# Third-from-last quarter's final output moved from VectorE to ScalarE and GpSimd, with its store and bank-release semaphores

A Trainium2 kernel in raw Bass, reviewed for correctness before it was run.

## The reference

~~~python
import numpy as np
import jax
import jax.numpy as jnp
def _softmax(x, axis=-1):
    return jax.nn.softmax(x, axis=axis)
def _gelu(x):
    return jax.nn.gelu(x, approximate=True)
def _silu(x):
    return jax.nn.silu(x)
def _sigmoid(x):
    return jax.nn.sigmoid(x)
def _layernorm(x, axis=-1, eps=1e-05):
    m = jnp.mean(x, axis=axis, keepdims=True)
    v = jnp.var(x, axis=axis, keepdims=True)
    return (x - m) / jnp.sqrt(v + eps)
def _scatter_add(tgt, idx, src, axis=0):
    return tgt.at[idx].add(src)
def _segment_sum(src, seg, n):
    return jax.ops.segment_sum(src, seg, n)
kernel_name = 'mk_adaln_ffn_d1_seqx_r8_5de5d0'
def setup_inputs(seed: int=0):
    np.random.seed(seed)
    _w = jnp.asarray
    def _rec_inputs():
        import jax
        import jax.numpy as jnp
        _rk = jax.random.key(seed)
        x = 7.22e-05 + 1 * jax.random.normal(jax.random.fold_in(_rk, 1), (32, 32, 256), jnp.float32)
        _lenS = 32 - jax.random.randint(jax.random.fold_in(_rk, 7), (32,), 0, max(1, 32 // 4) + 1, jnp.int32)
        _lenS2 = 32 - jax.random.randint(jax.random.fold_in(_rk, 8), (32,), 0, max(1, 32 // 4) + 1, jnp.int32)
        cond_2048 = 0.0061147 + 1.02565 * jax.random.normal(jax.random.fold_in(_rk, 11), (32, 256), jnp.float32)
        return (x, cond_2048)
    x, cond_2048 = _rec_inputs()
    def _L0_cond_setup():
        import jax, jax.numpy as jnp
        import numpy as np
        DIM = 256
        H = 16
        DH = 128
        INNER = H * DH
        MLP = 4 * DIM
        B, T = (2, 256)
        EPS = 1e-06
        def _ln(x):
            mu = jnp.mean(x, axis=-1, keepdims=True)
            var = jnp.var(x, axis=-1, keepdims=True)
            return (x - mu) * jax.lax.rsqrt(var + EPS)
        key = jax.random.key(seed)
        ks = jax.random.split(key, 12)
        s = 0.02
        return {'x': jax.random.normal(ks[0], (B, T, DIM), jnp.float32), 'timestep_embed': jax.random.normal(ks[1], (B, DIM), jnp.float32), 'ada_w': jax.random.normal(ks[2], (DIM, 6 * DIM), jnp.float32) * s, 'ada_b': jnp.zeros((6 * DIM,), jnp.float32), 'qkv_w': jax.random.normal(ks[3], (DIM, 3 * INNER), jnp.float32) * s, 'qkv_b': jnp.zeros((3 * INNER,), jnp.float32), 'out_w': jax.random.normal(ks[4], (INNER, DIM), jnp.float32) * s, 'out_b': jnp.zeros((DIM,), jnp.float32), 'ffn_w1': jax.random.normal(ks[5], (DIM, MLP), jnp.float32) * s, 'ffn_b1': jnp.zeros((MLP,), jnp.float32), 'ffn_w2': jax.random.normal(ks[6], (MLP, DIM), jnp.float32) * s, 'ffn_b2': jnp.zeros((DIM,), jnp.float32)}
    _L0_cond_all = _L0_cond_setup()
    _L0_cond_in = {k: v for k, v in _L0_cond_all.items() if k in ('ada_w', 'ada_b', 'qkv_w', 'qkv_b', 'out_w', 'out_b', 'ffn_w1', 'ffn_b1', 'ffn_w2', 'ffn_b2')}
    del _L0_cond_all
    def _L0_ffn_setup():
        import jax, jax.numpy as jnp
        import numpy as np
        EPS = 1e-08
        def _rmsnorm(x, g):
            return g * (x * jax.lax.rsqrt(jnp.mean(x * x, axis=-1, keepdims=True) + EPS))
        def _act_quant(x):
            scale = 127.0 / jnp.clip(jnp.max(jnp.abs(x), axis=-1, keepdims=True), 0.0001, None)
            y = jnp.clip(jnp.round(x * scale), -128, 127) / scale
            return x + jax.lax.stop_gradient(y - x)
        def _ternary_quant(w):
            s = jnp.mean(jnp.abs(w))
            wq = jnp.round(jnp.tanh(w / (s + EPS))) * jnp.arctanh(s)
            return w + jax.lax.stop_gradient(wq - w)
        def _linear_bit(x, w, g):
            xq = _act_quant(_rmsnorm(x, g))
            wq = _ternary_quant(w)
            return jnp.einsum('bsd,od->bso', xq, wq)
        key = jax.random.key(seed)
        k = jax.random.split(key, 4)
        B, S, D, H = (4, 256, 256, 1024)
        std_up = float(np.sqrt(2.0 / (D + H)))
        std_dn = float(np.sqrt(2.0 / (H + D)))
        return {'x': jax.random.normal(k[0], (B, S, D), dtype=jnp.float32), 'w1': jax.random.normal(k[1], (H, D), dtype=jnp.float32) * std_up, 'g1': jnp.ones((D,), dtype=jnp.float32), 'w2': jax.random.normal(k[2], (H, D), dtype=jnp.float32) * std_up, 'g2': jnp.ones((D,), dtype=jnp.float32), 'w3': jax.random.normal(k[3], (D, H), dtype=jnp.float32) * std_dn, 'g3': jnp.ones((H,), dtype=jnp.float32)}
    _L0_ffn_all = _L0_ffn_setup()
    _L0_ffn_in = {k: v for k, v in _L0_ffn_all.items() if k in ('w1', 'g1', 'w2', 'g2', 'w3', 'g3')}
    del _L0_ffn_all
    return {'x': x, 'cond_2048': cond_2048, 'L0_cond_ada_w': _L0_cond_in['ada_w'], 'L0_cond_ada_b': _L0_cond_in['ada_b'], 'L0_cond_qkv_w': _L0_cond_in['qkv_w'], 'L0_cond_qkv_b': _L0_cond_in['qkv_b'], 'L0_cond_out_w': _L0_cond_in['out_w'], 'L0_cond_out_b': _L0_cond_in['out_b'], 'L0_cond_ffn_w1': _L0_cond_in['ffn_w1'], 'L0_cond_ffn_b1': _L0_cond_in['ffn_b1'], 'L0_cond_ffn_w2': _L0_cond_in['ffn_w2'], 'L0_cond_ffn_b2': _L0_cond_in['ffn_b2'], 'L0_ffn_w1': _L0_ffn_in['w1'], 'L0_ffn_g1': _L0_ffn_in['g1'], 'L0_ffn_w2': _L0_ffn_in['w2'], 'L0_ffn_g2': _L0_ffn_in['g2'], 'L0_ffn_w3': _L0_ffn_in['w3'], 'L0_ffn_g3': _L0_ffn_in['g3']}
def reference(x, cond_2048, L0_cond_ada_w, L0_cond_ada_b, L0_cond_qkv_w, L0_cond_qkv_b, L0_cond_out_w, L0_cond_out_b, L0_cond_ffn_w1, L0_cond_ffn_b1, L0_cond_ffn_w2, L0_cond_ffn_b2, L0_ffn_w1, L0_ffn_g1, L0_ffn_w2, L0_ffn_g2, L0_ffn_w3, L0_ffn_g3):
    import jax
    import jax.numpy as jnp
    def _L0_cond_ref(x, timestep_embed, ada_w, ada_b, qkv_w, qkv_b, out_w, out_b, ffn_w1, ffn_b1, ffn_w2, ffn_b2):
        import jax, jax.numpy as jnp
        import numpy as np
        DIM = 256
        H = 16
        DH = 128
        INNER = H * DH
        MLP = 4 * DIM
        B, T = (2, 256)
        EPS = 1e-06
        def _ln(x):
            mu = jnp.mean(x, axis=-1, keepdims=True)
            var = jnp.var(x, axis=-1, keepdims=True)
            return (x - mu) * jax.lax.rsqrt(var + EPS)
        Bc, Tc, D = x.shape
        ada = (timestep_embed @ ada_w + ada_b)[:, None, :]
        shift1, scale1, gate1, shift2, scale2, gate2 = jnp.split(ada, 6, axis=-1)
        x1 = _ln(x) * (1.0 + scale1) + shift1
        qkv = (x1 @ qkv_w + qkv_b).reshape(Bc, Tc, 3, H, DH)
        q, k, v = (qkv[:, :, 0], qkv[:, :, 1], qkv[:, :, 2])
        scale = DH ** (-0.5)
        attn = jnp.einsum('bthd,bshd->bhts', q, k) * scale
        attn = jax.nn.softmax(attn, axis=-1)
        attn_out = jnp.einsum('bhts,bshd->bthd', attn, v).reshape(Bc, Tc, INNER)
        attn_out = attn_out @ out_w + out_b
        x = x + gate1 * attn_out
        x2 = _ln(x) * (1.0 + scale2) + shift2
        h = jax.nn.gelu(x2 @ ffn_w1 + ffn_b1, approximate=False)
        x = x + gate2 * (h @ ffn_w2 + ffn_b2)
        return x
    def _L0_ffn_ref(x, w1, g1, w2, g2, w3, g3):
        import jax, jax.numpy as jnp
        import numpy as np
        EPS = 1e-08
        def _rmsnorm(x, g):
            return g * (x * jax.lax.rsqrt(jnp.mean(x * x, axis=-1, keepdims=True) + EPS))
        def _act_quant(x):
            scale = 127.0 / jnp.clip(jnp.max(jnp.abs(x), axis=-1, keepdims=True), 0.0001, None)
            y = jnp.clip(jnp.round(x * scale), -128, 127) / scale
            return x + jax.lax.stop_gradient(y - x)
        def _ternary_quant(w):
            s = jnp.mean(jnp.abs(w))
            wq = jnp.round(jnp.tanh(w / (s + EPS))) * jnp.arctanh(s)
            return w + jax.lax.stop_gradient(wq - w)
        def _linear_bit(x, w, g):
            xq = _act_quant(_rmsnorm(x, g))
            wq = _ternary_quant(w)
            return jnp.einsum('bsd,od->bso', xq, wq)
        swish = jax.nn.silu(_linear_bit(x, w1, g1))
        x_v = _linear_bit(x, w2, g2)
        h = swish * x_v
        return _linear_bit(h, w3, g3)
    x = x + _L0_ffn_ref(_L0_cond_ref(x, cond_2048, L0_cond_ada_w, L0_cond_ada_b, L0_cond_qkv_w, L0_cond_qkv_b, L0_cond_out_w, L0_cond_out_b, L0_cond_ffn_w1, L0_cond_ffn_b1, L0_cond_ffn_w2, L0_cond_ffn_b2), L0_ffn_w1, L0_ffn_g1, L0_ffn_w2, L0_ffn_g2, L0_ffn_w3, L0_ffn_g3)
    return x
_drawn_inputs = setup_inputs
def setup_inputs(seed=0):
    import zlib
    import numpy as np
    out = dict(_drawn_inputs(seed))
    spreads = {'L0_cond_ada_b': (0.0, 0.1),
     'L0_cond_qkv_b': (0.0, 0.1),
     'L0_cond_out_b': (0.0, 0.1),
     'L0_cond_ffn_b1': (0.0, 0.31),
     'L0_cond_ffn_b2': (0.0, 0.1),
     'L0_ffn_g1': (1.0, 0.2),
     'L0_ffn_g2': (1.0, 0.2),
     'L0_ffn_g3': (1.0, 0.2)}
    factors = {}
    for name, (base, spread) in spreads.items():
        noise = np.random.default_rng([zlib.crc32(name.encode()), seed]).standard_normal(out[name].shape)
        drawn = base * np.exp(spread * noise) if base else spread * noise
        out[name] = jnp.asarray(drawn.astype(out[name].dtype))
    for name, factor in factors.items():
        out[name] = (out[name] * factor).astype(out[name].dtype)
    return out
~~~

## The kernel before

This version passed the check below.

Parts that the change does not touch are left out, as marked.

~~~python
from contextlib import ExitStack
import concourse.bass as bass
from concourse import mybir
F32 = mybir.dt.float32
F32R = mybir.dt.float32r
BF16 = mybir.dt.bfloat16
F16 = mybir.dt.float16
FP8 = mybir.dt.float8e4
ALU = mybir.AluOpType
ACT = mybir.ActivationFunctionType
AX = mybir.AxisListType
P = 128
LN_EPS = 1e-6
RMS_EPS = 1e-8
QUANT_FLOOR = 1e-4
QUANT_CAP = 127.0 / QUANT_FLOOR
ROWS = 1.5 * 2.0 ** 10
ROUND = 1.5 * 2.0 ** 23 + 0x6600
ATANH_HALF = 0.5493061443340549
TERN_ORDER = (2, 0, 1)
SIZE = {F32: 4, F32R: 4, BF16: 2, F16: 2, FP8: 1}
class Count:
# ... lines 23 to 42 left out
def adaln_bitffn(nc, x, cond, ada_w, ada_b, qkv_w, qkv_b, out_w, out_b, ffn_w1, ffn_b1, ffn_w2, ffn_b2,
                 w1, g1, w2, g2, w3, g3, out):
    NB, TB, D = x.shape
    T = NB * TB
    NT = T // P
    KD = D // P
    INNER = out_w.shape[0]
    DH = P
    H = INNER // DH
    HG = 4
    NG = H // HG
    GC = HG * DH
    MLP = ffn_w1.shape[1]
    MT = MLP // P
    BPT = P // TB
    SM_SCALE = float(DH) ** -0.5
    QT = 2 * P
    NQ = T // QT
    QB = QT // TB
    NPROJ = HG + 2
    ADA_COPIES = 4
    HALVES = 2
    HW = GC // HALVES
    MC = MLP // 2
    HALF = 2 * NQ
    NU = 2 * HALF
    assert NG == 4 and NQ == 4 and KD == 2
    TERN_UNITS = (3, 5, 6)
# ... lines 71 to 83 left out
    gate_rows_d = nc.dram_tensor("gate_rows_scratch", (NB, 2 * D), F32, kind="Internal").ap()
# ... lines 85 to 87 left out
    with ExitStack() as ctx:
        floor = Floor(nc)
        sb, at = floor.new, floor.at
        def sem(name):
            return ctx.enter_context(nc.semaphore(name))
# ... lines 93 to 96 left out
        NBIAS = 6 * KD + 3 * H + MT
# ... lines 98 to 104 left out
        CH = 2 * KD * HW
        VW = KD * GC
        SLOT = HALVES * CH
        WO = SLOT + VW
# ... lines 109 to 211 left out
        proj_banks, att_banks, wide_banks = [ctx.enter_context(nc.psum_tensor(name, [P, 2, 512], F32))
                                             for name in ("proj_banks", "att_banks", "wide_banks")]
        proj_bank, att_bank, wide_bank = [[pair[:, i, :] for i in range(2)] for pair in (proj_banks, att_banks, wide_banks)]
        out_bank, turn_bank = [ctx.enter_context(nc.psum_tensor(name, [P, 512], F32)) for name in ("out_bank", "turn_bank")]
# ... lines 216 to 223 left out
        END_Z = [(b, t, c) for b in (NQ - 2, NQ - 1) for t in range(2) for c in range(2)]
# ... lines 225 to 321 left out
        sq_ready = sem("sq_ready")
        ms_ready = sem("ms_ready")
        rms_ready = sem("rms_ready")
        q_scaled = sem("q_scaled")
        q_rounded = sem("q_rounded")
        q_rounded_act = sem("q_rounded_act")
        deq_made = sem("deq_made")
        q_turned = sem("q_turned")
        q_kept = sem("q_kept")
        z_mm = sem("z_mm")
        silu_done = sem("silu_done")
        h_ready = sem("h_ready")
        hsq_ready = sem("hsq_ready")
        hms_ready = sem("hms_ready")
        hrms_ready = sem("hrms_ready")
        h_weighted = sem("h_weighted")
        hq_scaled = sem("hq_scaled")
        hq_rounded = sem("hq_rounded")
        hdeq_made = sem("hdeq_made")
        late_rounded = sem("late_rounded")
        hq_turned = sem("hq_turned")
        hq_kept = sem("hq_kept")
        last_mm = sem("last_mm")
        half_turned = sem("half_turned")
        half_kept = sem("half_kept")
        half_kept_dve = sem("half_kept_dve")
        table_loaded = sem("table_loaded")
        out_ready = sem("out_ready")
        out_sent = sem("out_sent")
        qkw_in = [sem(f"qkw_in{c}") for c in range(HALVES)]
        ada1_in = [sem(f"ada1_in{i}") for i in range(2)]
        x_in = [sem(f"x_in{i}") for i in range(NQ)]
        x_again = [sem(f"x_again{i}") for i in range(NQ)]
        bv_in = [sem(f"bv_in{s}") for s in range(2)]
        tern_in = [sem(f"tern_in{i}") for i in range(3)]
        block = ctx.enter_context(nc.Block())
        @block.sync
        def _(sp):
            def load_qk(g, c):
                for s in range(2):
                    c0 = s * INNER + g * GC + c * HW
                    sp.dma_start(stage[:, c * CH + s * KD * HW:c * CH + (s + 1) * KD * HW].rearrange(
                        "p (k c) -> p k c", k=KD), qkvw_d[:, :, c0:c0 + HW]).then_inc(qkw_in[c], 16)
            def load_v(g):
                c0 = 2 * INNER + g * GC
                sp.dma_start(stage[:, SLOT:WO].rearrange("p (k c) -> p k c", k=KD),
                             qkvw_d[:, :, c0:c0 + GC]).then_inc(vw_in, 16)
            def load_wo(g):
                sp.dma_start(wo_stage, wo_d[:, g * HG:(g + 1) * HG, :]).then_inc(wo_in, 16)
            def load_bv(g):
                c0 = 2 * INNER + g * GC
                sp.dma_start(bv_row[:, g % 2, :], row(qkv_b[c0:c0 + GC])).then_inc(bv_in[g % 2], 16)
            def qk_split(g, c):
                sp.wait_ge(qk_hi, HALVES * g + c + 1)
                sp.wait_ge(qk_lo, HALVES * g + c + 1)
# ... lines 377 to 387 left out
            def load_x(Q, done):
                sp.dma_start(xin[:, 2 * Q:2 * Q + 2, :], x_d[:, 2 * Q:2 * Q + 2, :]).then_inc(done, 16)
            sp.dma_start(cond_rows, cond).then_inc(cond_in, 16)
            for i in (1, 0):
# ... lines 392 to 434 left out
            load_v(2)
            load_wo(2)
            sp.wait_ge(tern_ready, 2)
            sp.dma_start(f2_stage, ffn2_d).then_inc(f2_in, 16)
            sp.wait_ge(gate1_read, 2)
            load_gate(gate1, 0, 2, gate1_in)
            sp.wait_ge(x_turned, NQ)
            load_gate(gate2, 1, 0, gate2_in)
            sp.wait_ge(v_kept, 2 * (HALF - 1))
            load_bv(2)
            for c in range(HALVES):
                qk_split(2, c)
                load_qk(3, c)
            sp.wait_ge(gate1_read, 3)
            load_gate(gate1, 0, 3, gate1_in)
            v_split(2)
            load_v(3)
            sp.wait_ge(tern_turned, 2 * len(TERN_ORDER))
            sp.dma_start(g3_row[:, :], row(g3)).then_inc(g3_in, 16)
            sp.wait_ge(v_kept, 2 * HALF)
            load_bv(3)
            wo_split(2)
            load_wo(3)
            sp.wait_ge(gate1_read, 4)
            load_gate(gate1, 0, 0, gate1_in)
            def store(b):
                for t in range(2):
                    sp.wait_ge(out_ready, 2 * b + t + 1)
                    sp.dma_start(out_d[:, 2 * b + t:2 * b + t + 1, :], xin[:, 2 * b + t:2 * b + t + 1, :]).then_inc(
                        out_sent, 16)
            for b in range(NQ):
                if 1 <= b < NQ - 1:
                    sp.wait_ge(ffn2_read, b)
                    load_gate(gate2, 1, b, gate2_in)
                sp.wait_ge(res_done, b + 1)
                load_x(b, x_again[b])
                if b < NQ - 1:
                    load_gate(gate1, 0, b + 1, gate1_in)
                if b == 1:
                    store(0)
            sp.wait_ge(out_read, NQ)
            load_gate(gate1, 1, NQ - 1, gate2_in)
            for b in range(1, NQ):
                store(b)
            sp.wait_ge(out_sent, 16 * NT)
        @block.tensor
        def _(pe):
            def three_pass(dst, pairs, start=True, stop=True, late=None, each=None):
                hi = [(a, c) for a, b, c, d in pairs]
                left_lo = [(b, c) for a, b, c, d in pairs]
                right_lo = [(a, d) for a, b, c, d in pairs]
                seq = hi + (left_lo + right_lo if late is not None and late[0] == "rhs" else right_lo + left_lo)
                for i, (l, r) in enumerate(seq):
                    if each is not None and i < len(pairs) and i % 2 == 0:
                        pe.wait_ge(each[0], each[1] + i // 2 + 1)
# ... lines 490 to 526 left out
            def first_qk_unit(u):
                Q = quarter(u)
# ... lines 529 to 552 left out
            def attend(u):
# ... lines 554 to 564 left out
                elif u > HALF:
# ... lines 566 to 568 left out
                    elif u % 2 == 1 and u > HALF + 1:
                        pe.wait_ge(gelu_done, MT * ((u - HALF) // 2))
                        if a >= 0:
                            pe.wait_ge(out_ready, 2 * a + 2)
                for t in range(2):
                    for h in range(HG):
# ... lines 575 to 624 left out
            def tern_total(p):
# ... lines 626 to 629 left out
                else:
                    pe.wait_ge(abs_read, p)
                pe.matmul(turn_bank[:, i:i + 1], ones[:, :], abs_sum[:, i:i + 1], start=True, stop=True).then_inc(abs_total, 1)
            def tern_turn(p):
                pe.wait_ge(tern_ready, p + 1)
# ... lines 635 to 704 left out
                if last:
                    mm.then_inc(ffn2_mm, 1)
            def end_ffn2(b, j):
                last = MT // 2 - 1
                if j == 0:
                    pe.wait_ge(out_read, NQ)
                pe.wait_ge(h_hi_made, (MT // 2) * b + j + 1)
                for t in range(2):
                    tok = slice(t * P, (t + 1) * P)
                    mm = three_pass(out_bank[:, t * D:(t + 1) * D],
                                    [(h_hi[:, m, tok], h_lo[:, m, tok], f2_hi[:, m, :], f2_lo[:, m, :])
                                     for m in (2 * j, 2 * j + 1)], start=(j == 0 and t == 0),
                                    stop=(j == last and t == 1),
                                    late=("lhsT", (h_lo_dve, 2 + j + 1)) if t == 0 else None)
                    if j == last:
                        mm.then_inc(ffn2_mm, 1)
            def q_turn(b, t, bank=turn_bank, xg=xg, alone=False, free=False):
                if alone:
                    pe.wait_ge(q_rounded_act, 2)
                else:
                    pe.wait_ge(q_rounded, 2 * (2 * b + t + 1))
                pe.wait_ge(ffn2_read, b + 1)
                if b == NQ - 2 and t == 0:
                    pe.wait_ge(hq_kept, 2 * b)
                if t == 1 and free:
                    pe.wait_ge(gelu_done, MT * (NQ - 1))
                elif alone:
                    pe.wait_ge(out_ready, 2 * (NQ - 2))
                elif t == 1 and not alone:
                    pe.wait_ge(q_kept, 2 * b + 1)
                dst = bank[:, t * D:(t + 1) * D].bitcast(F16)
                for i in range(2):
                    for k in range(KD):
                        mm = pe.transpose(dst[:, (i * KD + k) * P:(i * KD + k + 1) * P],
                                          rounded(xg[:, t, i, k * P:(k + 1) * P]), ident_h[:, :])
                mm.then_inc(q_turned, 1)
            def z_product(b, t, c, banks=wide_bank, held=None):
                if c == 0:
                    pe.wait_ge(q_kept, 2 * b + t + 1)
                if b < NQ - 2 and 2 * t + c > 0:
                    held = 4 * b + 2 * t + c
                for i in range(2):
                    if held is not None:
                        pe.wait_ge((silu_done, h_ready)[i], held)
                    for k in range(KD):
                        mm = pe.matmul(banks[i][:, :], qt_bf[:, b, t, i * KD + k, :], w12t[:, i, k, c * MC:(c + 1) * MC],
                                       start=(k == 0), stop=(k == KD - 1))
                mm.then_inc(z_mm, 1)
            def end_z(i):
                b, t, c = END_Z[i]
                earlier = [j for j in range(i) if end_z_banks[j] is end_z_banks[i]]
                held = 4 * (NQ - 2) + earlier[-1] + 1 if earlier else None
                if not earlier:
                    if end_z_banks[i] is wide_bank:
                        pe.wait_ge(gelu_done, MT * (NQ - 1))
# ... lines 760 to 763 left out
                z_product(b, t, c, end_z_banks[i], held)
            def hq_turn(b, t, rows, bank=turn_bank):
                pe.wait_ge(hq_rounded, 2 * b + t + 1)
                if t == 0:
# ... lines 768 to 777 left out
            def last_product(b, t, dst, cols, rows):
                pe.wait_ge(hq_kept, 2 * b + t + 1)
                for m in range(MT):
                    mm = pe.matmul(dst[:, cols], rows[:, m, :], w3t[:, m, :], start=(m == 0), stop=(m == MT - 1))
                mm.then_inc(last_mm, 1)
            def last_of_pair(a, b, t):
                pe.wait_ge(gelu_done, MT * b + 6)
# ... lines 785 to 948 left out
            def half_product(t, i):
# ... lines 950 to 958 left out
                if i == 1:
                    mm.then_inc(last_mm, 1)
            end_hq_turn(0, turn_bank)
            keep_running(4)
# ... lines 963 to 974 left out
        def _(dve):
# ... lines 976 to 1002 left out
            def x1_make(Q):
# ... lines 1004 to 1009 left out
                hi = x1_hi[:, Q]
                dve.tensor_tensor(d4, d4, conditions(0, Q), ALU.add).then_inc(x1_ready, 1)
                dve.wait_ge(x1_ready, Q + 1)
                dve.tensor_copy(hi, x2).then_inc(x1_hi_made, 1)
                dve.wait_ge(x1_hi_made, Q + 1)
                dve.tensor_tensor(x1_lo[:, Q], x2, hi.bitcast(F32), ALU.subtract).then_inc(x1_lo_made, 1)
            def ada_part(i, n, src, scale, copies=1):
                cols = slice(KD, 2 * KD) if scale else slice(0, KD)
                first = 3 * KD * i
# ... lines 1019 to 1022 left out
                if scale:
                    dve.scalar_tensor_tensor(dst, made, 1.0, bias, ALU.add, ALU.add).then_inc(ada_made, 1)
                else:
                    dve.tensor_tensor(dst, made, bias, ALU.add).then_inc(ada_made, 1)
            def low_qk(c):
                s = slice(c * CH, (c + 1) * CH)
                dve.wait_ge(qk_hi, c + 1)
                dve.tensor_tensor(w_lo[0][:, s], stage[:, s], w_hi[0][:, s].bitcast(F32), ALU.subtract).then_inc(qk_lo, 1)
            def opening_x():
# ... lines 1032 to 1039 left out
                dve.wait_ge(x1_scaled, 1)
                dve.tensor_tensor(d4, d4, conditions(0, 0), ALU.add).then_inc(x1_ready, 1)
                low_qk(0)
                dve.wait_ge(x1_hi_made, 1)
# ... lines 1044 to 1153 left out
            def end_x2_scale(b):
# ... lines 1155 to 1159 left out
                for t in range(2):
                    dve.wait_ge(x2_scaled, b + t + 1)
                    dve.tensor_tensor(d4[t], d4[t], conditions(2 * KD, b, BPT, t * BPT), ALU.add).then_inc(x2_ready, 1)
                for t in range(2):
                    dve.wait_ge(x2_ready, b + t + 1)
                    tok = slice(t * P, (t + 1) * P)
                    dve.tensor_copy(x1_hi[:, b, :, tok], late_x2[:, :, tok]).then_inc(x2_hi_made, 1)
                for t in range(2):
                    x2_low(b, b + t + 1, late_x2, slice(t * P, (t + 1) * P))
            def ffn_residual(b, bank=turn_bank, xa=xa, gate=gate2):
                dve.wait_ge(bias_made, b + 1)
                dve.wait_ge(ffn2_mm, 2 * b + 2)
                f3 = bank[:, :].rearrange("p (i d) -> p i d", i=2)
                dve.tensor_tensor(gb, f3, gate[:, :, :], ALU.mult).then_inc(ffn2_read, 1)
                dve.wait_ge(ffn2_read, b + 1)
                dve.tensor_tensor(xa[:, :, :], xa[:, :, :], gb, ALU.add).then_inc(xc_ready, 1)
            def quantise_weigh(b, t, xa=xa, xg=xg):
                dve.wait_ge(xc_ready, b + 1)
# ... lines 1178 to 1181 left out
            def quantise_round(b, t, maxima, xg=xg):
# ... lines 1183 to 1188 left out
                for i in range(2):
                    dve.tensor_scalar(xg[:, t, i, :], xg[:, t, i, :], qscale[:, t, i:i + 1], ROUND, ALU.mult,
                                      ALU.add).then_inc(q_rounded, 1)
            def quantise_deq(b, t):
                n = steps.up(dve.tensor_scalar(qmax[:, t, :], amax[:, t, :], rms[:, t:t + 1], 127.0, ALU.mult, ALU.max))
# ... lines 1194 to 1197 left out
            def end_quantise(b, xa, xg, first, between):
# ... lines 1199 to 1214 left out
                for t in range(2):
                    for i in range(2):
                        dve.tensor_scalar(xg[:, t, i, :], xg[:, t, i, :], qscale[:, t, i:i + 1], ROUND, ALU.mult,
                                          ALU.add).then_inc(q_rounded, 1)
                    if t == 0:
                        between()
# ... lines 1221 to 1226 left out
            def last_gate(b):
                dve.wait_ge(bias_made, b + 1)
                dve.wait_ge(ffn2_mm, 2 * b + 2)
                f3 = out_bank[:, :].rearrange("p (i d) -> p i d", i=2)
                dve.tensor_tensor(gb, f3, gate1[:, :, :], ALU.mult).then_inc(ffn2_read, 1)
            def last_add(b):
                dve.wait_ge(ffn2_read, b + 1)
                dve.tensor_tensor(late_xa[:, :, :], late_xa[:, :, :], gb, ALU.add).then_inc(xc_ready, 1)
            def last_weigh(b):
                dve.wait_ge(xc_ready, b + 1)
# ... lines 1237 to 1251 left out
            def last_round(b):
                dve.wait_ge(q_scaled, b - (NQ - 2) + 1)
                for i in range(2):
                    dve.tensor_scalar(xg[:, 0, i, :], xg[:, 0, i, :], qscale[:, 0, i:i + 1], ROUND, ALU.mult,
                                      ALU.add).then_inc(q_rounded, 1)
            def last_product(b):
                dve.wait_ge(rms_ready, 2 * b + 2)
# ... lines 1259 to 1296 left out
            def hidden_deq(b, t):
# ... lines 1298 to 1300 left out
                dve.tensor_scalar(hdeq[:, b % 2, t:t + 1], hqmax[:, b % 2, t:t + 1], 0.5 / 127.0 / QUANT_CAP, alpha[:, 2:3], ALU.mult,
                                  ALU.mult).then_inc(hdeq_made, 1)
            def hidden_weigh(b, t):
                dve.wait_ge(hsq_ready, 2 * b + t + 1)
                return weigh(h_tiles[t], g3_row[:, :], h_tiles[t])
            def hidden_round(b, t, maximum):
                ffn_after(steps.up(hidden_scales(b, t, maximum)))
                dve.tensor_scalar(h_tiles[t], h_tiles[t], hqscale[:, b % 2, t:t + 1], ROUND, ALU.mult, ALU.add).then_inc(hq_rounded, 1)
                hidden_deq(b, t)
            def output(b, t, src):
                tile = xin[:, 2 * b + t, :]
                dve.wait_ge(x_again[b], 16)
                dve.wait_ge(hdeq_made, 2 * b + t + 1)
                dve.scalar_tensor_tensor(tile, src, hdeq[:, b % 2, t:t + 1], tile, ALU.mult, ALU.add).then_inc(out_ready, 1)
            def outputs(b, bank=wide_bank[0]):
                dve.wait_ge(last_mm, 2 * b + 2)
                for t in range(2):
                    output(b, t, bank[:, t * D:(t + 1) * D])
# ... lines 1319 to 1327 left out
            for u in range(HALF):
                if u == 0:
# ... lines 1330 to 1337 left out
                    dve.wait_ge(gate_bias_in, 32)
                    dve.tensor_tensor(gate_rows, side[0:NB, :], gate_bias, ALU.add).then_inc(gate_rows_made, 1)
                else:
                    if u == 2:
# ... lines 1342 to 1444 left out
            residual_stats(b, late_xa)
            h_low(a, 2)
            x2_norm(b, late_xa)
            h_low(a, 3)
            end_x2_scale(b)
            ffn_residual(a, proj_bank[0])
            end_quantise(a, xa, late_xg[:, :, :, :], lambda: h_low(b, 0), lambda: h_low(b, 1))
            for j in range(2, MT // 2):
                h_low(b, j)
            half = [slice(i * MC, (i + 1) * MC) for i in range(2)]
            def scale_last(t, inverse):
                dve.wait_ge(hrms_ready, 2 * b + t + 1)
                ffn_after(inverse)
                dve.tensor_scalar(hqscale[:, b % 2, t:t + 1], hqrec[:, b % 2, t:t + 1], 127.0, hrms[:, b % 2, t:t + 1],
                                  ALU.mult, ALU.min).then_inc(hq_scaled, 1)
            def round_last(t):
                dve.wait_ge(hq_scaled, 2 + t + 1)
                for i in range(2):
                    dve.tensor_scalar(late_weighted[:, t, half[i]], late_weighted[:, t, half[i]], hqscale[:, b % 2, t:t + 1],
                                      ROUND, ALU.mult, ALU.add).then_inc(hq_rounded, 1)
            end_hidden(0, late_h)
            end_hidden(1, late_h)
            last_gate(b)
            last_add(b)
            weighed = last_weigh(b)
            maxima = last_amax(weighed)
            inverse = last_inverse(maxima)
            outputs(a - 1, turn_bank)
            last_scale(b, inverse)
            last_round(b)
            product = last_product(b)
            last_deq(b, product)
            end_hidden(2, late_h)
            end_hidden(3, late_h)
            dve.wait_ge(h_weighted, 2)
            maximum0 = hidden_max(a, 0, late_hw[0])
            inverse0 = inverse_of(a, 0, maximum0)
            scale_of(a, 0, inverse0)
            end_hidden(4, h_tiles)
            end_hidden(5, h_tiles)
            dve.wait_ge(h_weighted, 4)
            maximum1 = hidden_max(a, 1, late_hw[1])
            end_hidden(6, h_tiles)
            end_hidden(7, h_tiles)
            inverse1 = inverse_of(a, 1, maximum1)
            scale_of(a, 1, inverse1)
            dve.wait_ge(h_ready, 4 * b + 4)
            weighed = weigh(h_tiles[1][:, half[1]], g3_row[:, half[1]], late_weighted[:, 1, half[1]])
            dve.wait_ge(h_weighted, 6)
            last_maximum0 = hidden_max(b, 0, late_weighted[:, 0, :])
            last_inverse0 = inverse_of(b, 0, last_maximum0)
            scale_last(0, last_inverse0)
            round_last(0)
            dve.wait_ge(h_weighted, 7)
            ffn_after(weighed)
# ... lines 1500 to 1505 left out
            ffn_after(n)
            dve.tensor_scalar(flat[3], flat[0], 127.0, alpha_q[:, 2:3], ALU.max, ALU.mult).then_inc(hdeq_made, 4)
            dve.wait_ge(half_turned, 4)
            dve.tensor_scalar(late_hqt[1][:, MT // 2:, :], end_half_bank[1][1][:, 0:D].bitcast(F16).rearrange(
                "p (m t) -> p m t", m=MT // 2), -ROWS, None, ALU.add).then_inc(half_kept_dve, 1)
            for i, src in enumerate((*end_last_bank[0], *end_last_bank[1])):
                dve.wait_ge(last_mm, 2 * a + i + 1)
                output(a + i // 2, i % 2, src[:, 0:D])
        @block.scalar
        def _(act):
            act.dma_start(xin[:, 0:2, :], x_d[:, 0:2, :]).then_inc(x_in[0], 16)
            act.dma_start(bias_rows[0:QKVB, :], ada_b.rearrange("(r c) -> r c", c=P)).then_inc(bias_in, 16)
            act.dma_start(bias_rows[QKVB:B1, :], qkv_b.rearrange("(r c) -> r c", c=P)).then_inc(bias_in, 16)
# ... lines 1519 to 1527 left out
            def exponent(u):
                act.wait_ge(shifted, u + 1)
                act.activation(scores[:, :, :], scores[:, :, :], ACT.Exp, scale=SM_SCALE).then_inc(exp_done, 1)
            def at_high(u, p):
                act.wait_ge(attended, 2 * u + 2)
# ... lines 1533 to 1605 left out
            def scale_rows():
                act.wait_ge(rows_in, 16 * 4)
                act.activation(g12_row[:, :, :], g12_row[:, :, :], ACT.Copy, scale=QUANT_CAP).then_inc(g_scaled, 1)
                act.wait_ge(g3_in, 16)
                act.activation(g3_row[:, :], g3_row[:, :], ACT.Copy, scale=QUANT_CAP).then_inc(g_scaled, 1)
            def keep_q(b, t, bank=turn_bank):
                act.wait_ge(q_turned, 2 * b + t + 1)
                act.activation(qt_bf[:, b, t, :, :], bank[:, t * D:(t + 1) * D].bitcast(F16).rearrange(
                    "p (j t) -> p j t", j=2 * KD), ACT.Copy, bias=-ROWS).then_inc(q_kept, 1)
            def silu(b, t, c, banks=wide_bank):
                n = 4 * b + 2 * t + c
# ... lines 1617 to 1620 left out
                act.activation(swish[:, c * MC:(c + 1) * MC], banks[0][:, :], ACT.Silu,
                               scale=deq[:, b % 2, t, 0:1]).then_inc(silu_done, 1)
            def end_silu(i):
                b, t, c = END_Z[i]
# ... lines 1625 to 1629 left out
                act.activation(late_swish[:, i % 4, :], end_z_banks[i][0][:, :], ACT.Silu,
                               scale=deq[:, b % 2, t, 0:1]).then_inc(silu_done, 1)
            def square_hidden(b, t, h=None, others=None):
                act.wait_ge(h_ready, 4 * b + 2 * t + 2)
# ... lines 1634 to 1638 left out
                act.activation(dump, (h or h_tiles)[t], ACT.Square, accum_out=hsq_sum[:, b % 2, t:t + 1]).then_inc(hsq_ready, 1)
            def keep_hq(b, t, dst, bank=turn_bank):
                act.wait_ge(hq_turned, 2 * b + t + 1)
                act.activation(dst, bank[:, :].bitcast(F16).rearrange("p (m t) -> p m t", m=MT), ACT.Copy,
# ... lines 1643 to 1651 left out
            for u in range(HALF):
# ... lines 1653 to 1677 left out
                elif u == 7:
                    act.wait_ge(ratio_ready, 1)
                    act.activation(alpha[:, :], ratio[:, :, 0], ACT.Ln).then_inc(ln_done, 1)
                    act.wait_ge(ln_done, 1)
                    act.activation(alpha_q[:, :], alpha[:, :], ACT.Copy, scale=0.5 / 127.0 / QUANT_CAP).then_inc(ln_done, 1)
                    load_table(ACT.Exp)
                if u in (2, 4, 6):
# ... lines 1685 to 1762 left out
            gelu(b, 3, end_ffn1_bank)
            h_high(b, 2)
            keep_q(a, 0)
            h_high(b, 3)
            def late_round(t):
                act.wait_ge(hq_scaled, t + 1)
                act.activation(late_hw[t], late_hw[t], ACT.Identity, scale=hqscale[:, a % 2, t:t + 1],
                               bias=round_col[:, :]).then_inc(late_rounded, 1)
            def keep_half(t, i):
                act.wait_ge(half_turned, 2 * t + i + 1)
                act.activation((hqt_bf[b][0], late_hqt[1])[t][:, i * MT // 2:(i + 1) * MT // 2, :],
                               end_half_bank[t][i][:, 0:D].bitcast(F16).rearrange("p (m t) -> p m t", m=MT // 2), ACT.Copy,
                               bias=-ROWS).then_inc(half_kept, 1)
            def round_tile():
                act.wait_ge(q_scaled, 2)
                for i in range(2):
                    act.activation(xg[:, 1, i, :], xg[:, 1, i, :], ACT.Identity, scale=qscale[:, 1, i:i + 1],
                                   bias=round_col[:, :]).then_inc(q_rounded_act, 1)
            load_table(ACT.Silu)
            keep_q(a, 1, wide_bank[1])
            end_silu(0)
            end_silu(1)
            square_hidden(a, 0, late_h, 6)
            end_silu(2)
            end_silu(3)
            square(b, 0, late_xa, 5)
            square(b, 1, late_xa, 5)
            round_tile()
            keep_q(b, 0, out_bank)
            keep_q(b, 1, turn_bank)
            end_silu(4)
            end_silu(5)
            end_silu(6)
            square_hidden(a, 1, late_h, 8)
            end_silu(7)
            square_hidden(b, 0, None, 8)
            late_round(0)
            square_hidden(b, 1, None, 8)
            late_round(1)
            keep_hq(a, 0, late_hqt[0][:, :, :])
            keep_hq(a, 1, hqt_bf[a][0], end_turn_bank)
            keep_half(0, 0)
            keep_half(0, 1)
            keep_half(1, 0)
        @block.gpsimd
        def _(pool):
            pool.memset(ident[:, :], 0.0).then_inc(ident_made, 1)
            pool.wait_ge(ident_made, 1)
            pool.affine_select(out=ident[:, :], in_=ident[:, :], compare_op=ALU.not_equal, fill=1.0, base=0,
                               pattern=[[-1, P]], channel_multiplier=1).then_inc(ident_made, 1)
            pool.memset(minus_half[:, :], -0.5).then_inc(const_made, 1)
            pool.memset(round_col[:, :], ROUND).then_inc(const_made, 1)
            pool.memset(ones[:, :], 1.0).then_inc(const_made, 1)
            pool.wait_ge(const_made, 3)
            def inv_sqrt(dst, src, made):
                pool.tensor_tensor(dst, src, minus_half[:, 0:src.shape[1]], ALU.pow).then_inc(made, 1)
            def x_rstd(i):
                pool.wait_ge(var_ready, 2 * i + 2)
                pool.tensor_scalar(var_eps[:, 2 * i:2 * i + 2], mv[:, 2 * i:2 * i + 2, 1], LN_EPS, None,
                                   ALU.add).then_inc(eps_added, 1)
                pool.wait_ge(eps_added, i + 1)
                inv_sqrt(rstd[:, 2 * i:2 * i + 2], var_eps[:, 2 * i:2 * i + 2], rstd_ready)
# ... lines 1825 to 1848 left out
            def accumulate(Q):
# ... lines 1850 to 1852 left out
                rows = out_b_row[:, :].unsqueeze(1).broadcast_to([P, 2, D])
                pool.tensor_tensor(xa[:, :, :], xa[:, :, :], rows, ALU.add).then_inc(acc_biased, 1)
                pool.wait_ge(acc_biased, Q + 1)
                pool.tensor_tensor(xa[:, :, :], xa[:, :, :], gate1[:, :, :], ALU.mult).then_inc(gate1_read, 1)
                pool.wait_ge(gate1_read, Q + 1)
                tiles = xin[:, 2 * Q:2 * Q + 2, :]
                pool.tensor_tensor(tiles, tiles, xa[:, :, :], ALU.add).then_inc(acc_done, 1)
            def x2_rstd(b):
                pool.wait_ge(var2_ready, 2 * b + 2)
                pool.tensor_scalar(var_eps2[:, :], mv2[:, :, 1], LN_EPS, None, ALU.add).then_inc(eps_added, 1)
                pool.wait_ge(eps_added, NQ + b + 1)
                inv_sqrt(rstd2[:, :], var_eps2[:, :], rstd2_ready)
# ... lines 1865 to 1870 left out
            def ffn_bias(b, xa=xa, gb=gb):
                pool.wait_ge(gb_made, b + 1)
                pool.wait_ge(xn2_ready, 2 * b + 2)
                pool.tensor_tensor(xa[:, :, :], xa[:, :, :], gb, ALU.add).then_inc(bias_made, 1)
            def h_low(b, j):
                m = slice(2 * j, 2 * j + 2)
                pool.wait_ge(h_hi_made, (MT // 2) * b + j + 1)
                pool.tensor_tensor(h_lo[:, m, :], hf(2 * j, 2), h_hi[:, m, :].bitcast(F32), ALU.subtract).then_inc(h_lo_made, 1)
            def rms_of(b, t):
# ... lines 1880 to 1882 left out
                pool.tensor_scalar(mean_sq[:, t:t + 1], sq_sum[:, t:t + 1], 1.0 / D, RMS_EPS, ALU.mult,
                                   ALU.add).then_inc(ms_ready, 1)
                pool.wait_ge(ms_ready, 2 * b + t + 1)
                inv_sqrt(rms[:, t:t + 1], mean_sq[:, t:t + 1], rms_ready)
            def rms_of_both(b):
                pool.wait_ge(deq_made, 2 * b)
                pool.wait_ge(sq_ready, 2 * b + 2)
                pool.tensor_scalar(mean_sq[:, :], sq_sum[:, :], 1.0 / D, RMS_EPS, ALU.mult, ALU.add).then_inc(ms_ready, 2)
                pool.wait_ge(ms_ready, 2 * b + 2)
                pool.tensor_tensor(rms[:, :], mean_sq[:, :], minus_half[:, :], ALU.pow).then_inc(rms_ready, 2)
            def hidden_rms(b, t):
                if b > 1:
                    pool.wait_ge(hdeq_made, 2 * (b - 2) + t + 1)
                pool.wait_ge(hsq_ready, 2 * b + t + 1)
                pool.tensor_scalar(hmean_sq[:, b % 2, t:t + 1], hsq_sum[:, b % 2, t:t + 1], 1.0 / MLP, RMS_EPS, ALU.mult,
                                   ALU.add).then_inc(hms_ready, 1)
                pool.wait_ge(hms_ready, 2 * b + t + 1)
                inv_sqrt(hrms[:, b % 2, t:t + 1], hmean_sq[:, b % 2, t:t + 1], hrms_ready)
# ... lines 1901 to 1929 left out
                        rms_of(a, t)
                gate_bias(b)
                x2_rstd(b)
                ffn_bias(b)
                if a >= 0:
                    for t in range(2):
                        hidden_rms(a, t)
                for j in range(MT // 2 if b < NQ - 2 else 2):
                    h_low(b, j)
            a, b = NQ - 2, NQ - 1
            def end_weigh(i, dst, h):
                q, t, c = END_Z[i]
                cols = slice(c * MC, (c + 1) * MC)
                pool.wait_ge(h_ready, 4 * (NQ - 2) + i + 1)
                pool.tensor_tensor(dst[:, cols], h[:, cols], g3_row[:, cols], ALU.mult).then_inc(h_weighted, 1)
            x2_rstd(b)
            rms_of(a, 0)
            rms_of(a, 1)
            pool.wait_ge(h_lo_dve, 6)
            gate_bias(b, gate1, late_gb)
            ffn_bias(b, late_xa, late_gb)
            pool.wait_ge(g_scaled, 2)
            end_weigh(0, late_hw[0], late_h[0])
            end_weigh(1, late_hw[0], late_h[0])
            hidden_rms(a, 0)
            rms_of(b, 0)
            rms_of(b, 1)
            pool.wait_ge(deq_made, 2 * NQ)
            end_weigh(2, late_hw[1], late_h[1])
            end_weigh(3, late_hw[1], late_h[1])
            end_weigh(4, late_weighted[:, 0], h_tiles[0])
            hidden_rms(a, 1)
            end_weigh(5, late_weighted[:, 0], h_tiles[0])
            hidden_rms(b, 0)
            end_weigh(6, late_weighted[:, 1], h_tiles[1])
            hidden_rms(b, 1)
_INS = ["x", "cond_2048", "L0_cond_ada_w", "L0_cond_ada_b", "L0_cond_qkv_w", "L0_cond_qkv_b", "L0_cond_out_w",
        "L0_cond_out_b", "L0_cond_ffn_w1", "L0_cond_ffn_b1", "L0_cond_ffn_w2", "L0_cond_ffn_b2", "L0_ffn_w1",
        "L0_ffn_g1", "L0_ffn_w2", "L0_ffn_g2", "L0_ffn_w3", "L0_ffn_g3"]
_OUT = ((32, 32, 256), "float32")
def kernel(**inputs):
    import numpy as np
    import concourse.bacc as bacc
    from concourse.bass_utils import run_bass_kernel_spmd
    nc = bacc.Bacc("TRN2", target_bir_lowering=False, num_devices=1)
    arrays, args = {}, []
    for name in _INS:
        a = np.ascontiguousarray(inputs[name])
        arrays[f"in_{name}"] = a
        args.append(nc.dram_tensor(f"in_{name}", a.shape, mybir.dt.from_np(a.dtype), kind="ExternalInput").ap())
    shape, dtype = _OUT
    args.append(nc.dram_tensor("out_0", shape, mybir.dt.from_np(np.dtype(dtype)), kind="ExternalOutput").ap())
    adaln_bitffn(nc, *args)
    r = run_bass_kernel_spmd(nc, [arrays], core_ids=[0])
    return r.results[0]["out_0"]
~~~

## The change

The tail of the kernel is bound by VectorE, which performed the dequantise-and-add for quarter `a - 1` just before the last quarter's quantisation scale. The change has ScalarE scale the finished product out of `turn_bank` into the idle `late_gb` buffer, and has GpSimd add it to the reloaded `x` tiles. Two new semaphores, `mid_scaled` and `mid_ready`, release the PSUM bank to TensorE and the tiles to the store queue. The `out_ready` thresholds are renumbered because VectorE no longer counts that quarter.

~~~diff
--- before.py
+++ after.py
@@ -345,8 +345,10 @@
         half_turned = sem("half_turned")
         half_kept = sem("half_kept")
         half_kept_dve = sem("half_kept_dve")
         table_loaded = sem("table_loaded")
+        mid_scaled = sem("mid_scaled")
+        mid_ready = sem("mid_ready")
         out_ready = sem("out_ready")
         out_sent = sem("out_sent")
         qkw_in = [sem(f"qkw_in{c}") for c in range(HALVES)]
         ada1_in = [sem(f"ada1_in{i}") for i in range(2)]
@@ -458,9 +460,12 @@
             sp.wait_ge(gate1_read, 4)
             load_gate(gate1, 0, 0, gate1_in)
             def store(b):
                 for t in range(2):
-                    sp.wait_ge(out_ready, 2 * b + t + 1)
+                    if b == NQ - 3:
+                        sp.wait_ge(mid_ready, 1)
+                    else:
+                        sp.wait_ge(out_ready, 2 * (b if b < NQ - 3 else b - 1) + t + 1)
                     sp.dma_start(out_d[:, 2 * b + t:2 * b + t + 1, :], xin[:, 2 * b + t:2 * b + t + 1, :]).then_inc(
                         out_sent, 16)
             for b in range(NQ):
                 if 1 <= b < NQ - 1:
@@ -728,9 +733,9 @@
                     pe.wait_ge(hq_kept, 2 * b)
                 if t == 1 and free:
                     pe.wait_ge(gelu_done, MT * (NQ - 1))
                 elif alone:
-                    pe.wait_ge(out_ready, 2 * (NQ - 2))
+                    pe.wait_ge(mid_scaled, 2)
                 elif t == 1 and not alone:
                     pe.wait_ge(q_kept, 2 * b + 1)
                 dst = bank[:, t * D:(t + 1) * D].bitcast(F16)
                 for i in range(2):
@@ -1468,9 +1473,8 @@
             last_add(b)
             weighed = last_weigh(b)
             maxima = last_amax(weighed)
             inverse = last_inverse(maxima)
-            outputs(a - 1, turn_bank)
             last_scale(b, inverse)
             last_round(b)
             product = last_product(b)
             last_deq(b, product)
@@ -1786,8 +1790,14 @@
             end_silu(2)
             end_silu(3)
             square(b, 0, late_xa, 5)
             square(b, 1, late_xa, 5)
+            for t in range(2):
+                act.wait_ge(last_mm, 2 * (a - 1) + t + 1)
+                act.wait_ge(hdeq_made, 2 * (a - 1) + t + 1)
+                act.wait_ge(bias_made, NQ)
+                act.activation(late_gb[:, t, :], turn_bank[:, t * D:(t + 1) * D], ACT.Copy,
+                               scale=hdeq[:, (a - 1) % 2, t:t + 1]).then_inc(mid_scaled, 1)
             round_tile()
             keep_q(b, 0, out_bank)
             keep_q(b, 1, turn_bank)
             end_silu(4)
@@ -1953,8 +1963,11 @@
             end_weigh(1, late_hw[0], late_h[0])
             hidden_rms(a, 0)
             rms_of(b, 0)
             rms_of(b, 1)
+            pool.wait_ge(x_again[a - 1], 16)
+            pool.wait_ge(mid_scaled, 2)
+            pool.tensor_tensor(xin[:, 2 * (a - 1):2 * a, :], xin[:, 2 * (a - 1):2 * a, :], late_gb, ALU.add).then_inc(mid_ready, 1)
             pool.wait_ge(deq_made, 2 * NQ)
             end_weigh(2, late_hw[1], late_h[1])
             end_weigh(3, late_hw[1], late_h[1])
             end_weigh(4, late_weighted[:, 0], h_tiles[0])
~~~

## The check

The check is the build for the chip, then a run in the instruction-level simulator with its race detector on. The run must end, and the outputs must be finite and agree with the reference within bounds. The ways it can end:

A. it passes
B. a data race: two accesses to the same memory (SBUF, PSUM or DRAM) that nothing orders, a PSUM bank conflict among them
C. a semaphore race: a wait that different increments can meet, or an increment or clear that is not ordered with a wait and can change what the wait sees
D. deadlock or hang: instructions wait on each other for ever, whether the build finds the cycle, the simulator stops, or the run times out
E. NaN or inf turns up in an output or on the way
F. wrong values: finite, but they differ from the reference by more than the check allows
G. a read of memory that was never written or still holds another tile's data, or an access out of bounds
H. the build refuses the kernel: no space, an operand or instruction that the hardware rules do not allow, or a check of the builder such as low-precision accumulation
I. the chip stops the program with an error

## The review, before the run

With NQ = 4, the tail has a = 2 and b = 3, so the moved quarter is 1.

**PSUM `turn_bank` (least trusted).** TensorE writes both halves of this one bank, and ScalarE now reads it.
- The removed `outputs(a - 1, turn_bank)` began with `dve.wait_ge(last_mm, 2 * b + 2)`, so both products were finished before any read.
- The new loop uses `act.wait_ge(last_mm, 2 * (a - 1) + t + 1)`. At t = 0 this passes at 3, while the product for t = 1 may still be writing columns 256–511 of the same bank.
- The bytes are disjoint, but the Trainium skill's PSUM page counts a TensorE write beside a ScalarE read in one bank and quadrant as a collision.
- What may still order them is ScalarE's position. It has already passed `end_silu(3)`, which follows `z_mm` of `end_z(3)`. It has also passed `square(b, 1, late_xa, 5)`, which follows `xc_ready` and so `ffn2_mm` at 8.
- If TensorE issues quarter 1's products before either of those, both are complete. If they come last as filler, only time separates them. The issue order is in the omitted part.
- ScalarE reaches the read after four Silu passes and three squares, so a real overlap looks unlikely.

**Bank release.** The `alone` branch of `q_turn` now waits `mid_scaled` at 2, which covers both ScalarE reads. It also waits `q_rounded_act` at 2. That comes after `round_tile`, which waits VectorE's `q_scaled`, so TensorE keeps its ordering after VectorE's earlier work.

**`late_gb`.** GpSimd writes it in `gate_bias` and reads it in `ffn_bias(b, late_xa, late_gb)`. That read increments `bias_made` to 4, and ScalarE waits `bias_made` at NQ = 4 before overwriting. GpSimd reads it back after `mid_scaled` reaches 2. Its longer life is safe only if no later buffer shares the address. The allocation is not shown, and this is the second doubt.

**`hdeq`.** Slot (a − 1) % 2 = 1 is read after `hdeq_made` reaches 3 and 4. VectorE rewrites it in the `flat[3]` operation, after `h_weighted` at 4. GpSimd raises that count only after its own `mid_scaled` wait, so the overwrite is ordered.

**`xin[:, 2:4, :]`.** GpSimd waits `x_again[1]` at 16 and updates both tiles in one instruction. Both stores wait `mid_ready` at 1, which is correct for one increment.

**`out_ready` counts.** Quarter 0 gives 2 and the final loop gives 4 more, so the total is 6. The stores wait for 1 and 2 (b = 0), 3 and 4 (b = 2), then 5 and 6 (b = 3). The `attend` wait `2 * a + 2` can never have meant quarter 1: VectorE produced that output only after the last FFN, which needs every `attend`. It stays at 2. `out_sent` still reaches 128. A hidden wait for 4 elsewhere could hang, if it stood ahead of work that quarter 2's output needs, but none is visible.

**Deadlock.** ScalarE blocks on `last_mm` at 4 just before `round_tile`. Before the change `round_tile` already depended on VectorE passing the same `last_mm` wait, so quarter 1's product cannot need anything later on ScalarE. GpSimd's new wait sits just before `deq_made` at 8, which depended on the same point. `bias_made` and `x_again[1]` come from earlier work.

**Lost VectorE wait.** VectorE no longer sees `last_mm` at 4 in the tail. It still sees `ffn2_mm` at 8, and `half_turned` before writing `late_hqt[1]`.

**Semaphore races.** `mid_scaled`, `mid_ready`, `out_ready`, `last_mm` and `hdeq_made` each have one incrementing engine.

**Instruction and numerics.** `ACT.Copy` with a `[P, 1]` scale reads PSUM and writes SBUF. The Trainium skill's ScalarE page allows per-partition pointer scales and keeps copy in every table set. GpSimd touches SBUF only, and shapes are [P, 2, 256] throughout. The arithmetic is the same multiply and add in fp32. `late_gb` is written in full before it is read.

Chances: A 0.53, B 0.30, C 0.02, D 0.05, E 0.01, F 0.04, G 0.02, H 0.02, I 0.01.

Forecast: A.

## The result

The version failed with a data race.

~~~text
PsumBankConflict: PSUM bank conflict (core 0): Activation READ(turn_bank) and the earlier PE WRITE(turn_bank) both use PSUM bank 7, partitions 0-31, and nothing orders them: the earlier instruction is PE instruction #2997 and engine Activation is only synchronized with PE instructions through #2989. Two engines may not access one 2048-byte PSUM bank within the same 32-partition quadrant at the same time, reads included and whether or not their bytes overlap (here partitions 0-127 on PE and 0-127 on Activation): the bank is one single-ported RAM per partition and the hardware does not arbitrate. On trn2 the NEFF runs to completion and NRT reports TRAINIUM_NC_ERROR_TYPE_PSUM_COLLISION (NRT_EXEC_COMPLETED_WITH_ERR, code 1004), a colliding read can return corrupted data and a colliding Activation or DVE write is mostly dropped; measured for every pairing of a PE write, an Activation read or write and a DVE read or write in one block, clean across quadrants and across banks. Order the two with a semaphore wait, or put them on different banks. (neuron-cc's scheduler fences such pairs, in a pass concourse does not run; Tile serializes the accesses to each PSUM bank.)
Prior Instruction I-3856 :  PE Matmult out=[dt.float32@turn_bank_set+256:[[512, 128], [1, 256]]] in=[dt.float8e4@w3t_92_set+1792:[[2048, 128], [1, 256]], dt.bfloat16@hqt_odd_128_set+1920:[[4096, 128], [1, 128]]] start_tensor_calc=False stop_tensor_calc=True tile_size=(128, 128) tile_position=(0, 0)  update:S[last_mm]++1
Current Instruction I-5575 : ACT Activation wait:S[bias_made]>=4 out=[dt.float32@late_gb_141_set:[[512, 128], [1, 256]]] in=[dt.float32@turn_bank_set:[[512, 128], [1, 256]], 0, dt.float32@hdeq_122_set+2:[[4, 128], [1, 1]], 0] func=ActivationFunctionType.Copy  update:S[mid_scaled]++1
~~~

## The repair

A later version passed the same check. Against the failing version:

~~~diff
--- before.py
+++ after.py
@@ -1786,19 +1786,19 @@
             keep_q(a, 1, wide_bank[1])
             end_silu(0)
             end_silu(1)
             square_hidden(a, 0, late_h, 6)
             end_silu(2)
             end_silu(3)
             square(b, 0, late_xa, 5)
             square(b, 1, late_xa, 5)
             for t in range(2):
-                act.wait_ge(last_mm, 2 * (a - 1) + t + 1)
+                act.wait_ge(last_mm, 2 * a)
                 act.wait_ge(hdeq_made, 2 * (a - 1) + t + 1)
                 act.wait_ge(bias_made, NQ)
                 act.activation(late_gb[:, t, :], turn_bank[:, t * D:(t + 1) * D], ACT.Copy,
                                scale=hdeq[:, (a - 1) % 2, t:t + 1]).then_inc(mid_scaled, 1)
             round_tile()
             keep_q(b, 0, out_bank)
             keep_q(b, 1, turn_bank)
             end_silu(4)
             end_silu(5)
~~~

## Why

**The fault.** The new ScalarE loop runs once per tile of quarter `a - 1`, with a = NQ − 2 = 2. Each trip begins with `act.wait_ge(last_mm, 2 * (a - 1) + t + 1)`, which waits for 3 at t = 0 and for 4 at t = 1.

TensorE's `last_product` raises `last_mm` once per tile, on the last of its MT = 8 matmuls. Quarter 0 brings the count to 2, and quarter 1 brings it to 3 for tile 0 and to 4 for tile 1.

Both tiles of quarter 1 lie in the one PSUM bank `turn_bank`: columns 0–255 for tile 0 and 256–511 for tile 1. At t = 0 ScalarE is therefore released when tile 0 is done. Nothing in that trip waits for tile 1's matmuls, which write the other half of the same bank.

**How the message fits.**
- The Activation reads `turn_bank_set` at offset 0, writes `late_gb` at offset 0, and takes its scale from `hdeq` at +2. With rows of 4, +2 is `hdeq[:, 1, 0:1]`. That is the t = 0 trip.
- The earlier matmul writes `turn_bank_set+256`, so it is tile 1. It reads `w3t` at +1792 = 7 × 256, so m = 7, the last of the eight. It carries `update:S[last_mm]++1`, the increment from 3 to 4.
- That matmul is PE #2997, and ScalarE is synchronized only through #2989. The gap of eight equals the eight matmuls of tile 1. This fits #2989 being the end of tile 0, which is what a wait for 3 gives.

The byte ranges are disjoint. The conflict is over the bank, which the message says counts "whether or not their bytes overlap".

The replaced code did not have this hole. `outputs(a - 1, turn_bank)` began with `dve.wait_ge(last_mm, 2 * b + 2)`. With b = 1 that waits for 4 before either tile is read.

**The repair.** Only one line changes: `act.wait_ge(last_mm, 2 * a)`, which is 4 on both trips. At t = 0 it raises the wait from 3 to 4, so #2997 has completed before the first read. At t = 1 the value is the same as before.

This is a cure. `then_inc` sits on the matmul itself, so reaching 4 means that tile 1's last write into its half of the bank has finished.

It adds no new dependency for the loop as a whole, since the t = 1 trip already needed 4 before `round_tile`. The bank's next user, the `alone` branch of `q_turn`, waits for `mid_scaled` at 2; no printed line makes tile 1's product wait for the first scaling. The passing run agrees.

**Not involved.** The waits on `hdeq_made` and `bias_made`, the reuse of `late_gb`, GpSimd's add with `mid_ready`, and the new `out_ready` thresholds all stand unchanged in the version that passed.

**Not settled.** The message states that nothing orders the two accesses. It does not say that they overlapped in time. The place of quarter 1's products in TensorE's stream is in omitted lines. The message does show that none of ScalarE's waits up to that read reaches #2997.

## On a chip

It could do harm on a chip: the Trainium skill's PSUM page says that a TensorE write and a ScalarE read of one bank and quadrant at once, even in disjoint columns, raise a collision error with status 1004, and that colliding reads mostly return wrong data, which here would go through `late_gb` into quarter 1's output. Whether the two would really meet depends on timing, since ScalarE has other work queued before this read; no chip run is shown.

## The review in hindsight

The review named the cause and chose the wrong letter. It marked `turn_bank` as least trusted, saw that the t = 0 wait passes at 3 while tile 1 "may still be writing columns 256–511 of the same bank", and noted that the removed call had waited for both products.

The step that went wrong is "so a real overlap looks unlikely". Under "What may still order them is ScalarE's position" the review rightly left open whether `z_mm` or `ffn2_mm` was raised after quarter 1's products, and said that the issue order is in the omitted part. The last sentence then put elapsed time in place of order, although the check asks whether anything orders the two accesses.

The printed code already leaned to B. The only semaphore raised by tile 1's product in `last_product` is `last_mm`, from 3 to 4. The old reader waited for 4. The new loop itself still waits for 4 at t = 1, which would be redundant if earlier waits had covered the product. Without a printed line that puts the products before a signal ScalarE had already observed, the lower wait was a lost edge, and B deserved more than 0.30.

The findings on `hdeq`, `mid_ready`, the `out_ready` counts and deadlock raised no false alarm, and the second doubt, over the address of `late_gb`, was not borne out. Those lines are unchanged in the version that passed.

## What to carry to other kernels

When a PSUM read moves to another engine or is split per tile, compare its wait with the last write into the whole bank, not with the write of the columns being read. Two tiles that share a 2 KiB bank and a partition quadrant need the later tile's semaphore count before the first is read, unless another wait provably orders that write before or after the read. An argument that the writer will have finished by then orders nothing; look for the semaphore value that proves it.
